# A change to a kernel

A Trainium2 kernel in Tile for eight cores. Each change is traced through the code before it is run; then its result is given, and at the end why.

## The inputs

From the reference program:

~~~python
kernel_name = 'mk_macaron_d1_jaxref_r4_24a286'
~~~

The reference program's inputs, by name, type and shape, before any split over the cores:

~~~text
L0_attn_x: bfloat16 [2, 2048, 256]
L0_attn_Wq: bfloat16 [256, 256]
L0_attn_bq: bfloat16 [256]
L0_attn_Wk: bfloat16 [256, 256]
L0_attn_bk: bfloat16 [256]
L0_attn_Wv: bfloat16 [256, 256]
L0_attn_bv: bfloat16 [256]
L0_attn_Wo: bfloat16 [256, 256]
L0_attn_bo: bfloat16 [256]
L0_ffn_gate_w: bfloat16 [16, 256]
L0_ffn_Wg: bfloat16 [16, 512, 256]
L0_ffn_Wu: bfloat16 [16, 512, 256]
L0_ffn_Wd: bfloat16 [16, 256, 512]
L0_ffn_Ws_g: bfloat16 [512, 256]
L0_ffn_Ws_u: bfloat16 [512, 256]
L0_ffn_Ws_d: bfloat16 [256, 512]
~~~

## The kernel

This version passes the check below. Parts that the changes do not touch are left out, as marked.

~~~python
import numpy as np
import ml_dtypes
import concourse.bass as bass
from concourse import mybir
from concourse.libnrt import (
    PhysicalAddress,
    get_dma_mask_from_physical,
    logical_to_physical_core_id,
)
from concourse.kernels.custom_comms.operand import DstId, remote_transfer
BF = mybir.dt.bfloat16
F32 = mybir.dt.float32
I32 = mybir.dt.int32
U32 = mybir.dt.uint32
U16 = mybir.dt.uint16
I16 = mybir.dt.int16
F16 = mybir.dt.float16
A = mybir.AluOpType
ACTF = mybir.ActivationFunctionType
AX = mybir.AxisListType
PSUM = bass.MemoryType.PSUM
P = 128
NT = 16
D = 256
FF = 512
# ... lines 26 to 30 left out
def input_shard_spec():
    return {
# ... lines 33 to 38 left out
        "L0_ffn_Wg": (G4, None, None),
        "L0_ffn_Wu": (G4, None, None),
        "L0_ffn_Wd": (G4, None, None),
    }
def _consts():
    f = {}
    b = {}
    p = np.arange(P)
    thr = np.zeros((P, ITERS, T), np.float32)
    for k in range(ITERS):
        thr[:, k, :] = np.arange(T) * (2.0 ** (-4 * (k + 1)))
    f["thr"] = thr.reshape(P, -1)
    f["iota16"] = np.tile(np.arange(16, dtype=np.float32), (P, 1))
    f["iota256"] = f["iota16"] * 16
    f["pidx"] = p.astype(np.float32)[:, None]
    ob = np.zeros((P, 1), np.float32)
    for h in range(4):
        ob[32 * h + 16 : 32 * h + 19] = 1.0
    f["onesb"] = ob
    f["ident"] = np.eye(P, dtype=np.float32)
    sel = np.zeros((P, P), np.float32)
    for m in range(P):
        sel[32 * (m // 32) + 16, m] = 1.0
    f["sel"] = sel
    mm = np.zeros((P, 16), np.float32)
    mm[p, p % 16] = 1.0
# ... lines 65 to 71 stand in the diff
    ms = np.zeros((P, P))
    for h in range(4):
        for i in range(16):
            ms[32 * h + i, 32 * h + i] = 1
            ms[32 * h + 16 + i, 32 * h + i] = 1
    b["msum"] = ms
    pq = np.zeros((P, P))
    for h in range(4):
        for i in range(16):
            pq[16 * h + i, 32 * h + i] = 1
# ... lines 82 to 84 left out
    b["permq"] = pq
    lq = np.zeros((P, 32))
    lk = np.zeros((P, 32))
# ... lines 88 to 92 left out
    theta = 1.0 / 10000.0 ** (np.arange(0, 16, 2) / 16.0)
    ang = np.arange(1, 2049)[None, :] * theta[:, None]
    ang = np.concatenate([ang, ang], 0)
    rope = np.concatenate([np.cos(ang), np.sin(ang)], 0).astype(np.float32)
    e = np.zeros((P, 2, P))
    for k in range(2):
        e[8 * k + p // 16, k, p] = 1
    tok = np.tile(np.arange(16)[None, :] * P + p[:, None], (1, 4))
    h = {"spread": e.reshape(P, 2 * P), "tok": tok}
    return f, b, h, rope
def _pack(d, np_dt):
# ... lines 104 to 108 left out
    return off, np.concatenate(cols, 1).astype(np_dt), c
NODE = 128
NOSYNC = mybir.DependencyInfo(mybir.DependencyClass.NoSync, mybir.DependencyReason.SCHED_ONLY)
SYNC = mybir.DependencyInfo(mybir.DependencyClass.Sync, mybir.DependencyReason.DATA)
def _phys(lg, node_id):
    return logical_to_physical_core_id(lg, node_id, trn_type="TRN2")
def exchange(tc, sends, outs, expect, after=(), to=None):
# ... lines 116 to 118 left out
    ) as cc:
        same = [_phys(l, 0) for l in range(NODE)] == [_phys(l, 1) for l in range(NODE)]
        for arm in tc.SwitchCoreId([mybir.EngineType.Pool], n=NODE if same else 4 * NODE):
            nid = arm.node_id_4 & 1
            ps = arm.pa.phys
            lg = next(l for l in range(NODE) if _phys(l, nid) == ps)
            me = lg % 8
            taken = 0
            trs = []
            for dst_rank, dst, src, n in sends(me):
                pd = _phys(lg - me + dst_rank, nid)
# ... lines 130 to 135 left out
                trs.append(
                    remote_transfer(
# ... lines 138 to 140 left out
                        src=src,
                        dst=dst,
                    )
                )
            if trs:
                sent = cc.remote_dma_fused(trs)
                for i in after:
                    tc.add_manual_dep(sent.ins, i.name, SYNC, reason="sends what these accumulate")
            else:
                cc.wait_entry_barrier(synchronizes=[])
            if to is not None and me == to:
                cc.wait_inc(cc.sems[0], expect, acquire=outs)
        if to is None:
            cc.wait_inc(cc.sems[0], expect, acquire=outs)
def kernel(tc, ins, outs):
    nc = tc.nc
    V, S, G, PE, SP = nc.vector, nc.scalar, nc.gpsimd, nc.tensor, nc.sync
    x = ins["L0_attn_x"][0]
    out = outs[0][:].rearrange("b t d -> (b t) d")
    fc, bc, hc, rope = _consts()
    foff, fdat, fn = _pack(fc, np.float32)
    boff, bdat, bn = _pack(bc, ml_dtypes.bfloat16)
# ... lines 163 to 172 stand in the diff
        cst = es.enter_context(tc.tile_pool(name="cst", bufs=1))
        pers = es.enter_context(tc.tile_pool(name="pers", bufs=1))
        x_sb = pers.tile([P, NT, D], BF, name="x_sb", tag="rec")
        xv = x.rearrange("(j p) d -> p j d", p=P)
        SP.dma_start(out=x_sb[:, 0:4], in_=xv[:, 0:4])
# ... lines 178 to 189 stand in the diff
        SP.dma_start(
            out=x_own[:],
            in_=x[bass.ds(own * 512, 512), :].rearrange("(a p) d -> p a d", p=P),
        )
        ch = cst.tile([P, hn], F16, name="ch")
        S.dma_start(out=ch[:], in_=hdram[:])
        def F(k):
            o, n = foff[k]
            return cf[:, o : o + n]
        def B(k):
            o, n = boff[k]
            return cb[:, o : o + n]
# ... lines 202 to 208 stand in the diff
        ones = cst.tile([P, P], BF, name="ones")
        V.memset(ones[:], 1.0)
        wT = es.enter_context(tc.tile_pool(name="wT", bufs=1))
        sm = es.enter_context(tc.tile_pool(name="sm", bufs=2))
        work = es.enter_context(tc.tile_pool(name="work", bufs=2))
        wes = contextlib.ExitStack()
        wst = wes.enter_context(tc.tile_pool(name="wst", bufs=2))
        wsg = wst.tile([P, 4, D], BF, name="wsg", bufs=1)
        wsu = wst.tile([P, 4, D], BF, name="wsu", bufs=1)
        wsd = wst.tile([P, 2, FF], BF, name="wsd", bufs=1)
# ... lines 219 to 235 stand in the diff
            load(SP, wq_sb[:, i], ins["L0_attn_" + n][:])
        bqk = wst.tile([64, 2], BF, name="bqk", bufs=1)
        load(SP, bqk[:, 0:1], ins["L0_attn_bq"][:].unsqueeze(1))
        load(SP, bqk[:, 1:2], ins["L0_attn_bk"][:].unsqueeze(1))
        bv_sb = wst.tile([P, 2], BF, name="bv_sb", bufs=1)
        load(SP, bv_sb[:], ins["L0_attn_bv"][:].rearrange("(k p) -> p k", p=P))
        bo_sb = wst.tile([1, D], BF, name="bo_sb", bufs=1)
        load(SP, bo_sb[:], ins["L0_attn_bo"][:].unsqueeze(0))
        wo_nat = wst.tile([P, 2, D], BF, name="wo_nat", bufs=1)
        load(SP, wo_nat[:], ins["L0_attn_Wo"][:].rearrange("(k p) i -> p k i", p=P))
        tab = [nc.dram_tensor(f"tab{i}", [2048, 264], U16) for i in range(2)]
        accd = [nc.dram_tensor(f"accd{i}", [2048, D], BF) for i in range(2)]
        zero = cst.tile([P, D], BF, name="zero")
        G.memset(zero[:], 0.0)
        for i in range(2):
            SP.dma_start(
                out=accd[i][:].rearrange("(p j) d -> p j d", p=P), in_=zero[:].unsqueeze(1).to_broadcast([P, NT, D])
            )
        wgT = wT.tile([P, 4, 2, FF], BF, name="wgT")
        wuT = wT.tile([P, 4, 2, FF], BF, name="wuT")
        wdT = wT.tile([P, 4, 4, D], BF, name="wdT")
        wsgT = wT.tile([P, 2, FF], BF, name="wsgT")
        wsuT = wT.tile([P, 2, FF], BF, name="wsuT")
        wsdT = wT.tile([P, 4, D], BF, name="wsdT")
        wqkT = wT.tile([P, 2, 2, P], BF, name="wqkT")
        wvT = wT.tile([P, 2, 64], BF, name="wvT")
        woT = wT.tile([P, 4, D], BF, name="woT")
        bqk_pad = wT.tile([P, 2], F32, name="bqk_pad")
        btot = wT.tile([1, D], BF, name="btot")
        gT = wT.tile([P, 2, 20], BF, name="gT")
        gTf = wT.tile([P, 2, 16], F32, name="gTf")
        gs = wT.tile([P, 20], F32, name="gs")
        def rstd_of(var, n):
            sd = sm.tile([P, n], F32, name=f"sd{n}")
            S.activation(out=sd[:], in_=var, func=ACTF.Sqrt, bias=F("eps"), scale=1.0)
            r = sm.tile([P, n], F32, name=f"rstd{n}")
            V.reciprocal(out=r[:], in_=sd[:])
            return r
        def ln_stats(src, n):
            st = sm.tile([P, n, 6], F32, name=f"st{n}")
            mv = sm.tile([P, n, 2], F32, name=f"mv{n}")
            for j in range(n):
                V.bn_stats(out=st[:, j], in_=src[:, j])
                V.bn_aggr(out=mv[:, j], in_=st[:, j])
            r = rstd_of(mv[:, :, 1], n)
# ... lines 281 to 298 stand in the diff
            V.tensor_tensor(out=lg, in0=raw, in1=lg, op=A.subtract)
            mx = sm.tile([P, n], F32, name=f"mx{n}")
            V.tensor_reduce(out=mx[:], in_=lg[:, :, off : off + 16], axis=AX.X, op=A.max)
            V.tensor_tensor(out=lg, in0=lg, in1=bc(mx[:]), op=A.subtract)
            V.tensor_tensor(out=lg, in0=lg, in1=bc(rs), op=A.mult)
            S.activation(out=lg, in_=lg, func=ACTF.Exp)
            sm_ = sm.tile([P, n], F32, name=f"sum{n}")
# ... lines 306 to 315 stand in the diff
                for j0, j1 in ((0, 10), (10, 16)):
                    js = slice(j0, j1)
                    V.tensor_tensor(
                        out=cmp[:, js],
                        in0=sc[:, js].unsqueeze(3).to_broadcast([P, j1 - j0, 4, T]),
                        in1=thr[:].unsqueeze(1).to_broadcast([P, j1 - j0, 4, T]),
# ... lines 322 to 328 stand in the diff
                    op0=A.is_ge, op1=A.mult,
                )
                lo = sm.tile([P, 4], F32, name="lo")
                V.tensor_reduce(out=lo[:], in_=cand[:], axis=AX.X, op=A.max)
                if k + 1 < ITERS:
                    thr = sm.tile([P, 4, T], F32, name="thr")
                    V.tensor_tensor(
                        out=thr[:],
                        in0=lo[:].unsqueeze(2).to_broadcast([P, 4, T]),
                        in1=F("thr")[:, (k + 1) * T : (k + 2) * T].unsqueeze(1).to_broadcast([P, 4, T]),
                        op=A.add,
                    )
            hi = sm.tile([P, 4], F32, name="hi")
            V.tensor_scalar(out=hi[:], in0=lo[:], scalar1=2.0 ** (-4 * ITERS), scalar2=None, op0=A.add)
            scv = sc.rearrange("p j e -> p e j")
            M = sm.tile([P, 4, 2, NT], BF, name="M")
            ge = sm.tile([P, 4, NT], BF, name="ge")
            V.tensor_tensor(out=M[:, :, 0], in0=scv, in1=hi[:].unsqueeze(2).to_broadcast([P, 4, NT]), op=A.is_ge)
            V.tensor_tensor(out=ge[:], in0=scv, in1=lo[:].unsqueeze(2).to_broadcast([P, 4, NT]), op=A.is_ge)
# ... lines 348 to 350 left out
            V.tensor_tensor_scan(out=run[:], data0=F("half"), data1=mf, initial=0.0, op0=A.mult, op1=A.add)
            cs = ps.tile([P, P], F32, tag="e", bufs=2, name="cs")
            PE.matmul(cs[:], B("trim1"), mf, start=True, stop=False)
            PE.matmul(cs[:], ones[:], run[:], start=False, stop=True)
            rank = sm.tile([P, 4, 2, NT], F32, name="rank")
            V.tensor_tensor(out=rank[:].rearrange("p e c j -> p (e c j)"), in0=cs[:], in1=mf, op=A.mult)
            pos = sm.tile([P, 4, NT], I16, name="pos")
            V.scalar_tensor_tensor(out=pos[:], in0=rank[:, :, 0], scalar=-1.0, in1=rank[:, :, 1], op0=A.add, op1=A.add)
            return pos
        def route(ps, pos, e0):
            pf = pos[:, e0 : e0 + 2].rearrange("p e j -> p (e j)")
# ... lines 362 to 364 left out
            hot = work.tile([P, 2, 16, 32], F16, name="hot", bufs=2)
# ... lines 366 to 369 left out
            Bl = work.tile([P, 16, 32], F16, name="Bl", bufs=2)
            V.tensor_tensor(
                out=Bl[:], in0=hot[:, 1], in1=H("tok")[:, 0:32].unsqueeze(1).to_broadcast([P, 16, 32]), op=A.mult
            )
            t16 = ps.tile([16, 2, 16], F32, tag="e", bufs=2, name="t16")
            for e in range(2):
                for j in range(NT):
                    c = 16 * e + j
                    PE.matmul(t16[:, e], hot[:, 0, :, c], Bl[:, :, c], start=(j == 0), stop=(j == NT - 1))
            t16s = sm.tile([16, 32], F16, name="t16s")
            V.tensor_copy(out=t16s[:], in_=t16[:].rearrange("p a b -> p (a b)"))
            sp = ps.tile([P, 2, 32], F32, tag="e", bufs=2, name="sp")
            for k in range(2):
                PE.matmul(sp[:, k], H("spread")[0:16, k * P : k * P + P], t16s[:], start=True, stop=True)
            pr = sm.tile([P, 4, 16], F32, name="pr")
            V.tensor_tensor(
                out=pr[:], in0=sp[:].rearrange("p k (c b) -> p (k c) b", b=16),
                in1=F("maskm").unsqueeze(1).to_broadcast([P, 4, 16]), op=A.mult,
            )
            idx = sm.tile([P, 2, 2], I32, name="idx", bufs=4)
# ... lines 390 to 397 stand in the diff
                idx, routed = route(ps, pos, e0)
                idxs += [idx[:, :, 0:1], idx[:, :, 1:2]]
                for e in range(2):
                    for k in range(2):
                        t = work.tile([P, 264], U16, name="xg", bufs=8)
                        G.indirect_dma_start(
                            out=t[:], out_offset=None, in_=tab[stage][:],
                            in_offset=bass.IndirectOffsetOnAxis(ap=idx[:, k, e : e + 1].bitcast(U32), axis=0),
                        )
                        xg.append(t)
            def glu(xT, wg, wu, n, hname, behind=None):
                h = work.tile([P, 4, n], BF, name=hname, tag="h", bufs=2)
                step = 512 // n
                for f0 in range(0, 4, step):
                    gp = ps.tile([P, step, n], F32, tag="g", bufs=2, name="gp")
                    up = ps.tile([P, step, n], F32, tag="u", bufs=2, name="up")
                    for w, o in ((wg, gp), (wu, up)):
                        for f in range(step):
                            for kd in range(2):
                                mm = PE.matmul(
                                    o[:, f], w[:, kd, (f0 + f) * P : (f0 + f + 1) * P], xT[:, kd],
                                    start=(kd == 0), stop=(kd == 1),
                                )
                                if behind is not None:
                                    tc.add_manual_dep(mm.ins, behind.name, NOSYNC, reason="fills the wait for the rows")
                    ga = work.tile([P, step, n], BF, name="ga", bufs=3)
                    S.activation(out=ga[:], in_=gp[:], func=ACTF.Gelu)
                    V.scalar_tensor_tensor(
# ... lines 426 to 442 stand in the diff
                for kd in range(2):
                    for k in range(2):
                        PE.transpose(tp[:, kd, k * P : k * P + P], xg[2 * e + k][:, kd * P : kd * P + P].bitcast(BF), ident)
                xgT = work.tile([P, 2, 256], BF, name="xgT")
                V.tensor_copy(out=xgT[:], in_=tp[:])
                h = glu(xgT, wgT[:, e], wuT[:, e], 256, "he")
# ... lines 449 to 455 stand in the diff
                    S.activation(out=eo[:], in_=o[:, k], func=ACTF.Copy, scale=w)
                    sd = G.indirect_dma_start(
                        out=accd[stage][:], out_offset=bass.IndirectOffsetOnAxis(ap=idxs[e][:, k].bitcast(U32), axis=0),
                        in_=eo[:], in_offset=None, compute_op=A.add,
                    ).ins
                    if k == 1:
                        tc.declare_no_dep(sd, scat[-1], reason="the two halves of one expert's slots hold different tokens")
# ... lines 463 to 468 stand in the diff
                return [
                    (b0 + w, rec[:, me % 4], accd[stage][512 * w : 512 * w + 512, :].rearrange("(a p) d -> p a d", p=P), 4)
                    for w in range(4)
                ]
            exchange(tc, sends, [rec[:]], 16, scat[-2:])
            res = pers.tile([P, 4, D], F32, name="res")
            for a2 in range(2):
                o = ps.tile([P, 2, D], F32, tag="e", bufs=2, name="rs")
                for s in range(4):
                    PE.matmul(
                        o[:].rearrange("p a d -> p (a d)"), ident,
                        rec[:, s, 2 * a2 : 2 * a2 + 2].rearrange("p a d -> p (a d)"),
                        start=(s == 0), stop=(s == 3),
                    )
                V.tensor_tensor(out=res[:, 2 * a2 : 2 * a2 + 2], in0=o[:], in1=acc[:, 2 * a2 : 2 * a2 + 2], op=A.add)
            return res
        with tc.tile_pool(name="ps1", bufs=1, space=PSUM) as ps, tc.tile_pool(name="f1", bufs=1) as f1:
# ... lines 486 to 497 stand in the diff
                for kd in range(2):
                    for j in range(4):
                        PE.transpose(t[:, kd, j * P : j * P + P], x_sb[:, 4 * q + j, kd * P : kd * P + P], ident)
                xT = work.tile([P, 2, 512], BF, name="xT")
                S.copy(out=xT[:], in_=t[:])
                for j in range(4):
                    for kd in range(2):
                        PE.matmul(raw[:, 4 * q + j], xT[:, kd, j * P : j * P + P], gT[:, kd], start=(kd == 0), stop=(kd == 1))
            mv, rs, nm = ln_stats(x_sb, NT)
            lg = f1.tile([P, NT, 20], F32, name="lg")
            softmax16(lg[:], raw[:], mv[:, :, 0], gs[:], rs[:], NT, 20, 4)
# ... lines 509 to 573 stand in the diff
                V.tensor_scalar(
                    out=xn1[:, a], in0=x1[:, a], scalar1=rs1[:, a : a + 1], scalar2=nm1[:, a : a + 1], op0=A.mult, op1=A.add
                )
            t = ps.tile([P, 2, 512], BF, tag="tr", bufs=2, name="xt")
            for kd in range(2):
                for a in range(4):
                    PE.transpose(t[:, kd, a * P : a * P + P], xn1[:, a, kd * P : kd * P + P], ident)
            xn1T = pers.tile([P, 2, 512], BF, name="xn1T")
            S.copy(out=xn1T[:], in_=t[:])
        wes.close()
        xall = pers.tile([P, 4, 2, 512], BF, name="xall", tag="part")
# ... lines 585 to 593 left out
        recy = pers.tile([P, 4, 512], BF, name="recy")
        with tc.tile_pool(name="at", bufs=1) as at:
            ropet = work.tile([P, 2048], F32, name="ropet", tag="st", bufs=1)
            for h in range(4):
                SP.dma_start(out=ropet[32 * h : 32 * h + 32], in_=rdram[:])
            Qt = at.tile([P, 2048], BF, name="Qt")
            Kt = at.tile([P, 2048], BF, name="Kt")
            Vt = at.tile([P, NT, 4, 32], BF, name="Vt")
            V.memset(Vt[:], 1.0)
            yT = at.tile([P, 4, 512], BF, name="yT")
            def qkv(ps, o, wide, parts=(0, 1, 2)):
                tb = slice(o * 512, o * 512 + 512)
                for i in parts:
                    if i == 2:
                        tv = ps.tile([P, 4, 64], F32, tag="O", bufs=2, name="tv")
                        for a in range(4):
                            for kd in range(2):
                                PE.matmul(tv[:, a], xall[:, o, kd, a * P : a * P + P], wvT[:, kd], start=(kd == 0), stop=(kd == 1))
# ... lines 612 to 615 left out
                    dst = (Qt, Kt)[i]
                    if wide:
                        t3 = ps.tile([P, 3, 512], F32, tag="S", bufs=2, name="pj")
# ... lines 619 to 621 left out
                    for kd in range(2):
                        PE.matmul(t, wqkT[:, i, kd], xall[:, o, kd], start=(kd == 0), stop=(kd == 1))
                    tr = at.tile([P, 512], BF, name="qkr", bufs=3)
                    V.scalar_tensor_tensor(
                        out=tr[:], in0=t, scalar=bqk_pad[:, i : i + 1], in1=ropet[:, tb], op0=A.add, op1=A.mult,
# ... lines 627 to 629 left out
                    PE.matmul(t2, B("msum"), tr[:], start=True, stop=True)
                    if i == 1:
                        V.tensor_scalar(out=dst[:, tb], in0=t2, scalar1=F("onesb"), scalar2=None, op0=A.add)
                    elif wide:
                        S.copy(out=dst[:, tb], in_=t2)
                    else:
                        V.tensor_copy(out=dst[:, tb], in_=t2)
# ... lines 637 to 644 left out
            def attention(ps, order, before):
                final = order[-1]
                def emit_s(Q, g):
                    t = ps.tile([P, 3, 512], F32, tag="S", bufs=2, name="St")
                    for n, bank in enumerate(g):
                        for kt, h, off, c0, w in bank:
                            PE.matmul(
# ... lines 652 to 655 left out
                    wd = g[0][-1][2] + g[0][-1][4]
                    S.activation(out=p[:, 0 : len(g), 0:wd], in_=t[:, 0 : len(g), 0:wd], func=ACTF.Exp, scale=0.25)
# ... lines 658 to 662 left out
                    for off, ns in offs.items():
                        v = p[:, ns[0] : ns[-1] + 1, off : off + P]
                        V.tensor_tensor(
                            out=v, in0=v, in1=B("tri").unsqueeze(1).to_broadcast([P, len(ns), P]), op=A.mult
                        )
                    return [(bank, p[:, n]) for n, bank in enumerate(g)]
                def norm(Q, O, c):
# ... lines 670 to 675 left out
                    V.tensor_tensor(out=yT[:, Q, cs], in0=O[:, cs], in1=rd[:], op=A.mult)
                def emit_pv(Q, quad, O, first):
                    for i in range(len(quad[0][0])):
                        for bank, p in quad:
                            kt, h, off, c0, w = bank[i]
                            PE.matmul(
# ... lines 682 to 684 left out
                    kt, _, _, _, w = quad[0][0][0]
# ... lines 686 to 690 left out
                def flush(keep):
                    while len(pend) >= 4 + keep:
                        emit_pv(pend[0][0], [(b_, p_) for _, b_, p_, _ in pend[:4]], pend[0][3], False)
                        del pend[:4]
                for Q in order:
# ... lines 696 to 705 left out
            def guard(ps):
                n2 = ps.tile([P, 512], F32, tag="O", bufs=2, name="n2")
                for c in range(4):
                    for t, w, i in ((Qt, "lq", 0), (Kt, "lk", 1)):
                        sq = at.tile([P, 512], BF, name="sq", bufs=2)
                        V.tensor_tensor(out=sq[:], in0=t[:, c * 512 : c * 512 + 512], in1=t[:, c * 512 : c * 512 + 512], op=A.mult)
                        PE.matmul(n2[32 * c : 32 * c + 32], B(w), sq[:], start=(i == 0), stop=(i == 1), skip_group_check=True)
# ... lines 713 to 715 left out
                PE.transpose(nt[:], nm_[:], F("ident"))
# ... lines 717 to 719 left out
                V.tensor_tensor(out=n4[:], in0=n8[:, 0:4], in1=n8[:, 4:8], op=A.mult)
# ... lines 721 to 723 left out
            def true_max():
                with tc.tile_pool(name="psm", bufs=1, space=PSUM) as ps:
                    red = at.tile([P, 64, 4], F32, name="red")
                    V.memset(red[:], -1e30)
                    for h in range(4):
                        for qt in range(NT):
                            for c in range(qt // 4 + 1):
                                n = min(4, qt + 1 - 4 * c) * P
                                t = ps.tile([P, 512], F32, tag="m", bufs=4, name="mt")
                                PE.matmul(
# ... lines 734 to 736 left out
                                if c == qt // 4:
                                    V.scalar_tensor_tensor(
                                        out=t[:, n - P : n], in0=B("ut"), scalar=-1e30, in1=t[:, n - P : n], op0=A.mult, op1=A.add
# ... lines 740 to 743 left out
                    V.tensor_scalar(out=mneg[:], in0=mneg[:], scalar1=-1.0, scalar2=None, op0=A.mult)
                    for i in range(3):
# ... lines 746 to 749 left out
                        PE.transpose(t[:], hb[:], ident)
                        hs_ = at.tile([64, P], BF, name="hs_", bufs=1)
                        V.tensor_copy(out=hs_[:], in_=t[:])
                        for h in range(4):
                            SP.dma_start(
                                out=Qt[32 * h + 16 + i : 32 * h + 17 + i, :].rearrange("o (a b) -> o a b", a=NT), in_=hs_[16 * h : 16 * h + 16, :]
                            )
            with tc.tile_pool(name="ps3", bufs=1, space=PSUM) as ps:
# ... lines 758 to 772 left out
            with tc.If(bad):
                true_max()
                with tc.tile_pool(name="ps5", bufs=1, space=PSUM) as ps:
# ... lines 776 to 782 left out
        with tc.tile_pool(name="ps4", bufs=1, space=PSUM) as ps, tc.tile_pool(name="f2", bufs=1) as f2:
            x2 = pers.tile([P, 4, D], F32, name="x2")
            for a2 in range(2):
                o = ps.tile([P, 2, D], F32, tag="e", bufs=2, name="wo")
                for a in range(2):
                    for s in range(4):
                        PE.matmul(
                            o[:, a], recy[:, s, (2 * a2 + a) * P : (2 * a2 + a + 1) * P], woT[:, s], start=(s == 0), stop=(s == 3)
                        )
                V.tensor_tensor(out=x2[:, 2 * a2 : 2 * a2 + 2], in0=o[:], in1=x1[:, 2 * a2 : 2 * a2 + 2], op=A.add)
            x2T = f2.tile([P, 2, 512], F32, name="x2T")
            x2t = [ps.tile([P, 512], F32, tag="tr", bufs=2, name="x2t") for _ in range(2)]
            for a in range(4):
                for kd in range(2):
                    PE.transpose(x2t[kd][:, a * P : a * P + P], x2[:, a, kd * P : kd * P + P], F("ident"))
            V.tensor_copy(out=x2T[:, 0], in_=x2t[0][:])
            S.copy(out=x2T[:, 1], in_=x2t[1][:])
            lp = ps.tile([P, 4, 16], F32, tag="e", bufs=2, name="lp")
            for a in range(4):
                for kd in range(2):
                    PE.matmul(lp[:, a], x2T[:, kd, a * P : a * P + P], gTf[:, kd], start=(kd == 0), stop=(kd == 1))
            mv2, rs2, nm2 = ln_stats(x2, 4)
            lg2 = f2.tile([P, 4, 16], F32, name="lg2")
            softmax16(lg2[:], lp[:], mv2[:, :, 0], gs[:, 4:20], rs2[:], 4, 16, 0)
            scs = pers.tile([P, 4, 4, 4], F32, name="scs")
            scored = V.tensor_copy(out=scs[:], in_=lg2[:].rearrange("p a (w e) -> p w a e", w=4)).ins
            scr = pers.tile([P, 4, 4, 4], F32, name="scr")
            xr = pers.tile([P, 4, 4, D], BF, name="xr", tag="rec")
            xn2b = pers.tile([P, 4, D], BF, name="xn2b")
            for a in range(4):
                if a < 2:
                    i_ = V.tensor_scalar(
                        out=xn2b[:, a], in0=x2[:, a], scalar1=rs2[:, a : a + 1], scalar2=nm2[:, a : a + 1], op0=A.mult, op1=A.add
                    )
                else:
                    i_ = S.activation(
                        out=xn2b[:, a], in_=x2[:, a], func=ACTF.Identity, scale=rs2[:, a : a + 1], bias=nm2[:, a : a + 1]
                    )
                tc.add_manual_dep(i_.ins, scored.name, NOSYNC, reason="the scores are sent first")
# ... lines 822 to 827 left out
                [scr[:]],
                16,
            )
            exchange(
                tc,
                lambda me: [
                    (me - me % 4 + w, xr[:, me % 4].rearrange("p a d -> p (a d)"), xn2b[:].rearrange("p a d -> p (a d)"), 4)
                    for w in range(4)
                ],
# ... lines 837 to 855 stand in the diff
            ov = out.rearrange("(r a p) d -> p r a d", r=8, p=P)
            SP.dma_start(out=ov[:, 0], in_=yb[:].rearrange("p (a d) -> p a d", d=D))
            for r in range(1, 8):
                eng = (SP, S)[r % 2]
                eng.dma_start(out=ov[:, r], in_=yall[:, r].rearrange("p (a d) -> p a d", d=D))
~~~

## The check

Each version is built for the chip and then run in the instruction-level simulator with its race detector on. The run must end, and the outputs must be finite and agree with the reference within bounds. A version can fail by a data race, a semaphore race, a deadlock, NaN or inf, wrong values, a read of memory that it has not written, or a refusal by the build. The simulator fills memory that was never written with NaN and refuses most reads of bytes that still belong to an earlier tile. Tile gives a tile its slot at its first write; tiles of one tag take their slots in the order in which the code first writes them, while other ready work may be reordered; a deadlock over slots is found when the kernel is built.

## Change 1, to the kernel above

~~~diff
--- before.py
+++ after.py
@@ -65,7 +65,6 @@
     f["maskm"] = mm
     f["eps"] = np.full((P, 1), EPS, np.float32)
     f["half"] = (np.arange(P) % 32 > 0).astype(np.float32)[None, :].repeat(P, 0)
-    b["ident"] = np.eye(P)
     b["trim1"] = -(p[:, None] > p[None, :]).astype(np.float32)
     b["ut"] = (p[:, None] < p[None, :]).astype(np.float32)
     b["tri"] = (p[:, None] <= p[None, :]).astype(np.float32)
@@ -163,10 +162,12 @@
     hoff, hdat, hn = _pack(hc, np.float16)
     hdram = nc.inline_tensor(hdat, name="cst_h")
     fdram = nc.inline_tensor(fdat, name="cst_f")
+    idram = nc.inline_tensor(np.eye(P).astype(ml_dtypes.bfloat16), name="cst_i")
     bdram = nc.inline_tensor(bdat, name="cst_b")
     rdram = nc.inline_tensor(rope, name="cst_rope")
     pid = SP.partition_id()
     own = SP.snap(pid % 4)
+    own_g = G.snap(G.partition_id() % 4)
     import contextlib
     es = contextlib.ExitStack()
     with es:
@@ -178,12 +179,14 @@
         S.dma_start(out=x_sb[:, 4:8], in_=xv[:, 4:8])
         SP.dma_start(out=x_sb[:, 8:12], in_=xv[:, 8:12])
         xload = S.dma_start(out=x_sb[:, 12:16], in_=xv[:, 12:16]).ins
-        cb = cst.tile([P, bn], BF, name="cb")
-        G.dma_start(out=cb[:], in_=bdram[:])
+        idb = cst.tile([P, P], BF, name="idb")
+        G.dma_start(out=idb[:], in_=idram[:])
         g_sb = cst.tile([20, D], BF, name="g_sb")
         gw = ins["L0_ffn_gate_w"]
         G.dma_start(out=g_sb[4:20], in_=gw[:])
-        SP.dma_start(out=g_sb[0:4], in_=gw[bass.ds(own * 4, 4), :])
+        G.dma_start(out=g_sb[0:4], in_=gw[bass.ds(own_g * 4, 4), :])
+        cb = cst.tile([P, bn], BF, name="cb")
+        S.dma_start(out=cb[:], in_=bdram[:])
         cf = cst.tile([P, fn], F32, name="cf")
         S.dma_start(out=cf[:], in_=fdram[:])
         x_own = pers.tile([P, 4, D], BF, name="x_own")
@@ -202,7 +205,7 @@
         def H(k):
             o, n = hoff[k]
             return ch[:, o : o + n]
-        ident = B("ident")
+        ident = idb[:]
         iox = cst.tile([P, 2, 16, 32], I16, name="iox")
         for i, k in enumerate(("iota256", "iota16")):
             G.tensor_copy(out=iox[:, i], in_=F(k).unsqueeze(2).to_broadcast([P, 16, 32]))
@@ -219,17 +222,17 @@
         def load(eng, out, in_):
             d = eng.dma_start(out=out, in_=in_)
             tc.add_manual_dep(d.ins, xload.name, SYNC, reason="the token rows come first")
-        load(G, wsg[:], ins["L0_ffn_Ws_g"][:].rearrange("(f p) d -> p f d", p=P))
-        load(G, wsu[:], ins["L0_ffn_Ws_u"][:].rearrange("(f p) d -> p f d", p=P))
-        load(G, wsd[:], ins["L0_ffn_Ws_d"][:].rearrange("(k p) f -> p k f", p=P))
+        load(SP, wsg[:], ins["L0_ffn_Ws_g"][:].rearrange("(f p) d -> p f d", p=P))
+        load(SP, wsu[:], ins["L0_ffn_Ws_u"][:].rearrange("(f p) d -> p f d", p=P))
+        load(SP, wsd[:], ins["L0_ffn_Ws_d"][:].rearrange("(k p) f -> p k f", p=P))
         wge, wue, wde = [], [], []
         for e in range(4):
-            a = wst.tile([P, 4, D], BF, name="wg", bufs=2)
-            load(G, a[:], ins["L0_ffn_Wg"][e].rearrange("(f p) d -> p f d", p=P))
-            b_ = wst.tile([P, 4, D], BF, name="wu", bufs=2)
-            load(G, b_[:], ins["L0_ffn_Wu"][e].rearrange("(f p) d -> p f d", p=P))
-            c_ = wst.tile([P, 2, FF], BF, name="wd", bufs=2)
-            load(G, c_[:], ins["L0_ffn_Wd"][e].rearrange("(k p) f -> p k f", p=P))
+            a = wst.tile([P, 4, D], BF, name="wg", bufs=4)
+            load(SP, a[:], ins["L0_ffn_Wg"][e].rearrange("(f p) d -> p f d", p=P))
+            b_ = wst.tile([P, 4, D], BF, name="wu", bufs=4)
+            load(SP, b_[:], ins["L0_ffn_Wu"][e].rearrange("(f p) d -> p f d", p=P))
+            c_ = wst.tile([P, 2, FF], BF, name="wd", bufs=4)
+            load(SP, c_[:], ins["L0_ffn_Wd"][e].rearrange("(k p) f -> p k f", p=P))
             wge.append(a), wue.append(b_), wde.append(c_)
         wq_sb = wst.tile([64, 3, D], BF, name="wq_sb", bufs=1)
         for i, n in enumerate(("Wq", "Wk", "Wv")):
@@ -281,18 +284,24 @@
             nm = sm.tile([P, n], F32, name=f"nm{n}")
             V.scalar_tensor_tensor(out=nm[:], in0=mv[:, :, 0], scalar=-1.0, in1=r[:], op0=A.mult, op1=A.mult)
             return mv, r, nm
-        def transpose_w2(ps, src, dst, eng):
+        def chain(after, inst):
+            if after is not None:
+                tc.add_manual_dep(inst.ins, after.name, NOSYNC, reason="PE takes the work in this order")
+            return inst.ins
+        def transpose_w2(ps, src, dst, eng, after=None):
             t = ps.tile([P, 2, FF], BF, tag="tr", bufs=2, name="trt")
             for kd in range(2):
                 for f in range(4):
-                    PE.transpose(t[:, kd, f * P : f * P + P], src[:, f, kd * P : kd * P + P], ident)
+                    after = chain(after, PE.transpose(t[:, kd, f * P : f * P + P], src[:, f, kd * P : kd * P + P], ident))
             eng(dst, t[:])
-        def transpose_wd(ps, src, dst, eng):
+            return after
+        def transpose_wd(ps, src, dst, eng, after=None):
             t = ps.tile([P, 4, D], BF, tag="tr", bufs=2, name="trt")
             for f in range(4):
                 for kd in range(2):
-                    PE.transpose(t[:, f, kd * P : kd * P + P], src[:, kd, f * P : f * P + P], ident)
+                    after = chain(after, PE.transpose(t[:, f, kd * P : kd * P + P], src[:, kd, f * P : f * P + P], ident))
             eng(dst, t[:])
+            return after
         def softmax16(lg, raw, mean, g_sum, rs, n, width, off):
             bc = lambda t: t.unsqueeze(2).to_broadcast([P, n, width])
             V.tensor_tensor(out=lg, in0=bc(mean), in1=g_sum.unsqueeze(1).to_broadcast([P, n, width]), op=A.mult)
@@ -306,10 +315,11 @@
             V.tensor_reduce(out=sm_[:], in_=lg[:, :, off : off + 16], axis=AX.X, op=A.add)
             V.reciprocal(out=sm_[:], in_=sm_[:])
             V.tensor_tensor(out=lg, in0=lg, in1=bc(sm_[:]), op=A.mult)
-        def topk(ps, sc):
+        def topk(ps, sc, between):
             thr = sm.tile([P, 4, T], F32, name="thr")
             lo = sm.tile([P, 4], F32, name="lo")
             V.tensor_copy(out=thr[:], in_=F("thr")[:, 0:T].unsqueeze(1).to_broadcast([P, 4, T]))
+            mm = None
             for k in range(ITERS):
                 cnt = ps.tile([P, 4 * T], F32, tag="e", bufs=2, name="cnt")
                 cmp = work.tile([P, NT, 4, T], BF, name="cmp")
@@ -322,7 +332,11 @@
                         op=A.is_ge,
                     )
                     for j in range(j0, j1):
-                        PE.matmul(cnt[:], ones[:], cmp[:, j].rearrange("p e t -> p (e t)"), start=(j == 0), stop=(j == NT - 1))
+                        i_ = PE.matmul(cnt[:], ones[:], cmp[:, j].rearrange("p e t -> p (e t)"), start=(j == 0), stop=(j == NT - 1))
+                        if between is not None:
+                            mm = chain(mm, i_)
+                if between is not None:
+                    mm = between(k, mm)
                 cand = sm.tile([P, 4, T], F32, name="cand")
                 V.scalar_tensor_tensor(
                     out=cand[:], in0=cnt[:].rearrange("p (e t) -> p e t", e=4), scalar=255.5, in1=thr[:],
@@ -390,8 +404,8 @@
             with nc.allow_low_precision("a sum with one nonzero term"):
                 last = V.tensor_reduce(out=idx[:].rearrange("p k e -> p (k e)"), in_=pr[:], axis=AX.X, op=A.add)
             return idx, last.ins
-        def ffn(ps, stage, sc, xoT, base, x2f=None):
-            pos = topk(ps, sc)
+        def ffn(ps, stage, sc, xo_late, base, between=None, idle=None):
+            pos = topk(ps, sc, between)
             xg = []
             idxs = []
             for e0 in (0, 2):
@@ -426,17 +440,6 @@
                         out=h[:, f0 : f0 + step], in0=ga[:], scalar=0.5, in1=up[:], op0=A.mult, op1=A.mult
                     )
                 return h
-            hs = glu(xoT, wsgT, wsuT, 512, "hs", routed)
-            acc = pers.tile([P, 4, D], F32, name="acc")
-            for a2 in range(2):
-                o = ps.tile([P, 2, D], F32, tag="e", bufs=2, name="so")
-                for a in range(2):
-                    for f in range(4):
-                        PE.matmul(
-                            o[:, a], hs[:, f, (2 * a2 + a) * P : (2 * a2 + a + 1) * P], wsdT[:, f],
-                            start=(f == 0), stop=(f == 3),
-                        )
-                V.tensor_tensor(out=acc[:, 2 * a2 : 2 * a2 + 2], in0=o[:], in1=base[:, 2 * a2 : 2 * a2 + 2], op=A.add)
             scat = []
             for e in range(4):
                 tp = ps.tile([P, 2, 256], BF, tag="tr", bufs=2, name="tp")
@@ -449,7 +452,7 @@
                 o = ps.tile([P, 2, D], F32, tag="e", bufs=2, name="eop")
                 for k in range(2):
                     for f in range(4):
-                        PE.matmul(o[:, k], h[:, f, k * P : k * P + P], wdT[:, e, f], start=(f == 0), stop=(f == 3))
+                        lastmm = PE.matmul(o[:, k], h[:, f, k * P : k * P + P], wdT[:, e, f], start=(f == 0), stop=(f == 3)).ins
                 for k in range(2):
                     w = xg[2 * e + k][:, 256:264].bitcast(F32)[:, e : e + 1]
                     eo = work.tile([P, D], BF, name="eo", bufs=4)
@@ -463,6 +466,19 @@
                     for o_ in scat[2 * e - 2 : 2 * e] if e else []:
                         tc.add_manual_dep(sd, o_.name, SYNC, reason="accumulates after the previous expert")
                     scat.append(sd)
+            hs = glu(xo_late(), wsgT, wsuT, 512, "hs", lastmm)
+            acc = pers.tile([P, 4, D], F32, name="acc")
+            for a2 in range(2):
+                o = ps.tile([P, 2, D], F32, tag="e", bufs=2, name="so")
+                for a in range(2):
+                    for f in range(4):
+                        PE.matmul(
+                            o[:, a], hs[:, f, (2 * a2 + a) * P : (2 * a2 + a + 1) * P], wsdT[:, f],
+                            start=(f == 0), stop=(f == 3),
+                        )
+                V.tensor_tensor(out=acc[:, 2 * a2 : 2 * a2 + 2], in0=o[:], in1=base[:, 2 * a2 : 2 * a2 + 2], op=A.add)
+            if idle is not None:
+                idle()
             rec = pers.tile([P, 4, 4, D], BF, name="rec", tag="rec")
             def sends(me):
                 b0 = me - me % 4
@@ -486,12 +502,12 @@
             g0 = ps.tile([P, 2, 20], BF, tag="tr", bufs=2, name="g0")
             for kd in range(2):
                 PE.transpose(g0[:, kd], g_sb[:, kd * P : kd * P + P], ident[0:20, 0:20])
-            V.tensor_copy(out=gT[:], in_=g0[:])
-            V.tensor_copy(out=gTf[:], in_=g0[:, :, 4:20])
+            S.copy(out=gT[:], in_=g0[:])
+            S.copy(out=gTf[:], in_=g0[:, :, 4:20])
             g1 = ps.tile([P, 20], F32, tag="e", bufs=2, name="g1")
             for kd in range(2):
                 PE.matmul(g1[:], ones[:], gT[:, kd], start=(kd == 0), stop=(kd == 1))
-            V.tensor_copy(out=gs[:], in_=g1[:])
+            S.copy(out=gs[:], in_=g1[:])
             raw = ps.tile([P, NT, 20], F32, tag="e", bufs=2, name="raw")
             for q in range(4):
                 t = ps.tile([P, 2, 512], BF, tag="tr", bufs=2, name="xt")
@@ -509,65 +525,75 @@
             tabs = work.tile([P, NT, 264], U16, name="tabs", tag="st", bufs=1)
             V.tensor_copy(out=tabs[:, :, 256:264].bitcast(F32), in_=lg[:, :, 0:4])
             for j in range(NT):
-                S.activation(
-                    out=tabs[:, j, 0:256].bitcast(BF), in_=x_sb[:, j], func=ACTF.Identity, scale=rs[:, j : j + 1], bias=nm[:, j : j + 1]
+                o_ = tabs[:, j, 0:256].bitcast(BF)
+                if j % 2:
+                    G.tensor_scalar(out=o_, in0=x_sb[:, j], scalar1=rs[:, j : j + 1], scalar2=nm[:, j : j + 1], op0=A.mult, op1=A.add)
+                else:
+                    S.activation(out=o_, in_=x_sb[:, j], func=ACTF.Identity, scale=rs[:, j : j + 1], bias=nm[:, j : j + 1])
+            SP.dma_start(out=tab[0][:].rearrange("(j p) c -> p j c", p=P), in_=tabs[:])
+            sc_copy = lambda o, i: S.copy(out=o, in_=i)
+            todo = []
+            for e in range(4):
+                todo += [
+                    (transpose_w2, wge[e], wgT[:, e]), (transpose_w2, wue[e], wuT[:, e]), (transpose_wd, wde[e], wdT[:, e]),
+                ]
+            todo += [(transpose_w2, wsg, wsgT[:]), (transpose_w2, wsu, wsuT[:]), (transpose_wd, wsd, wsdT[:])]
+            def between(k, after):
+                for _ in range((1, 2, 2, 2, 2, 2)[k]):
+                    f, src, dst = todo.pop(0)
+                    after = f(ps, src, dst, sc_copy, after)
+                return after
+            def xno_late():
+                while todo:
+                    f, src, dst = todo.pop(0)
+                    f(ps, src, dst, sc_copy)
+                xno = f1.tile([P, 4, D], U16, name="xno")
+                SP.dma_start(
+                    out=xno[:], in_=tab[0][bass.ds(own * 512, 512), 0:256].rearrange("(a p) d -> p a d", p=P)
                 )
-            SP.dma_start(out=tab[0][:].rearrange("(j p) c -> p j c", p=P), in_=tabs[:])
-            mvo, rso, nmo = ln_stats(x_own, 4)
-            xno = f1.tile([P, 4, D], BF, name="xno")
-            for a in range(4):
-                V.tensor_scalar(
-                    out=xno[:, a], in0=x_own[:, a], scalar1=rso[:, a : a + 1], scalar2=nmo[:, a : a + 1], op0=A.mult, op1=A.add
-                )
-            t = ps.tile([P, 2, 512], BF, tag="tr", bufs=2, name="xt")
-            for kd in range(2):
-                for a in range(4):
-                    PE.transpose(t[:, kd, a * P : a * P + P], xno[:, a, kd * P : kd * P + P], ident)
-            xnoT = f1.tile([P, 2, 512], BF, name="xnoT")
-            S.copy(out=xnoT[:], in_=t[:])
-            sc_copy = lambda o, i: S.copy(out=o, in_=i)
-            transpose_w2(ps, wsg, wsgT[:], sc_copy)
-            transpose_w2(ps, wsu, wsuT[:], sc_copy)
-            transpose_wd(ps, wsd, wsdT[:], sc_copy)
-            for e in range(4):
-                transpose_w2(ps, wge[e], wgT[:, e], sc_copy)
-                transpose_w2(ps, wue[e], wuT[:, e], sc_copy)
-                transpose_wd(ps, wde[e], wdT[:, e], sc_copy)
-            x1 = ffn(ps, 0, lg[:, :, 0:4], xnoT[:], x_own)
-            for i in range(2):
-                t = ps.tile([P, 2, P], F32, tag="e", bufs=2, name="wqp")
+                t = ps.tile([P, 2, 512], BF, tag="tr", bufs=2, name="xt")
                 for kd in range(2):
-                    PE.matmul(t[:, kd], wq_sb[:, i, kd * P : kd * P + P], B("permq")[0:64], start=True, stop=True)
-                S.copy(out=wqkT[:, i], in_=t[:])
-            t = ps.tile([P, 2, 64], F32, tag="e", bufs=2, name="wvp")
-            for kd in range(2):
-                PE.matmul(t[:, kd], wq_sb[:, 2, kd * P : kd * P + P], ident[0:64, 0:64], start=True, stop=True)
-            S.copy(out=wvT[:], in_=t[:])
-            t = ps.tile([P, 2], F32, tag="e", bufs=2, name="bqp")
-            PE.matmul(t[:], B("permq")[0:64], bqk[:], start=True, stop=True)
-            V.tensor_copy(out=bqk_pad[:], in_=t[:])
-            wop = wst.tile([P, 2, 16, 32], BF, name="wop", bufs=1)
-            V.memset(wop[:], 0.0)
-            V.tensor_copy(out=wop[:, :, :, 0:16], in_=wo_nat[:].rearrange("p k (h i) -> p k h i", i=16))
-            for s in range(4):
-                t = ps.tile([P, D], BF, tag="tr", bufs=2, name="wot")
-                for k in range(2):
-                    PE.transpose(t[:, k * P : k * P + P], wop[:, k, 4 * s : 4 * s + 4].rearrange("p h i -> p (h i)"), ident)
-                S.copy(out=woT[:, s], in_=t[:])
-            wnT = wst.tile([P, 2, D], BF, name="wnT", bufs=1)
-            t = ps.tile([P, 2, D], BF, tag="tr", bufs=2, name="wnt")
-            for ki in range(2):
-                for ko in range(2):
-                    PE.transpose(t[:, ki, ko * P : ko * P + P], wo_nat[:, ko, ki * P : ki * P + P], ident)
-            S.copy(out=wnT[:], in_=t[:])
-            t = ps.tile([1, D], F32, tag="e", bufs=2, name="btp")
-            for ki in range(2):
-                PE.matmul(t[:], bv_sb[:, ki : ki + 1], wnT[:, ki], start=(ki == 0), stop=(ki == 1))
-            V.tensor_tensor(out=btot[:], in0=t[:], in1=bo_sb[:], op=A.add)
-            t = ps.tile([P, D], F32, tag="e", bufs=2, name="btb")
-            PE.matmul(t[:], ones[0:1, :], btot[:], start=True, stop=True)
+                    for a in range(4):
+                        PE.transpose(t[:, kd, a * P : a * P + P], xno[:, a, kd * P : kd * P + P].bitcast(BF), ident)
+                xnoT = f1.tile([P, 2, 512], BF, name="xnoT")
+                S.copy(out=xnoT[:], in_=t[:])
+                return xnoT[:]
             btb = pers.tile([P, D], F32, name="btb")
-            S.copy(out=btb[:], in_=t[:])
+            def attention_weights():
+                for i in range(2):
+                    t = ps.tile([P, 2, P], F32, tag="e", bufs=2, name="wqp")
+                    for kd in range(2):
+                        PE.matmul(t[:, kd], wq_sb[:, i, kd * P : kd * P + P], B("permq")[0:64], start=True, stop=True)
+                    S.copy(out=wqkT[:, i], in_=t[:])
+                t = ps.tile([P, 2, 64], F32, tag="e", bufs=2, name="wvp")
+                for kd in range(2):
+                    PE.matmul(t[:, kd], wq_sb[:, 2, kd * P : kd * P + P], ident[0:64, 0:64], start=True, stop=True)
+                S.copy(out=wvT[:], in_=t[:])
+                t = ps.tile([P, 2], F32, tag="e", bufs=2, name="bqp")
+                PE.matmul(t[:], B("permq")[0:64], bqk[:], start=True, stop=True)
+                V.tensor_copy(out=bqk_pad[:], in_=t[:])
+                wop = wst.tile([P, 2, 16, 32], BF, name="wop", bufs=1)
+                V.memset(wop[:], 0.0)
+                V.tensor_copy(out=wop[:, :, :, 0:16], in_=wo_nat[:].rearrange("p k (h i) -> p k h i", i=16))
+                for s in range(4):
+                    t = ps.tile([P, D], BF, tag="tr", bufs=2, name="wot")
+                    for k in range(2):
+                        PE.transpose(t[:, k * P : k * P + P], wop[:, k, 4 * s : 4 * s + 4].rearrange("p h i -> p (h i)"), ident)
+                    S.copy(out=woT[:, s], in_=t[:])
+                wnT = wst.tile([P, 2, D], BF, name="wnT", bufs=1)
+                t = ps.tile([P, 2, D], BF, tag="tr", bufs=2, name="wnt")
+                for ki in range(2):
+                    for ko in range(2):
+                        PE.transpose(t[:, ki, ko * P : ko * P + P], wo_nat[:, ko, ki * P : ki * P + P], ident)
+                S.copy(out=wnT[:], in_=t[:])
+                t = ps.tile([1, D], F32, tag="e", bufs=2, name="btp")
+                for ki in range(2):
+                    PE.matmul(t[:], bv_sb[:, ki : ki + 1], wnT[:, ki], start=(ki == 0), stop=(ki == 1))
+                V.tensor_tensor(out=btot[:], in0=t[:], in1=bo_sb[:], op=A.add)
+                t = ps.tile([P, D], F32, tag="e", bufs=2, name="btb")
+                PE.matmul(t[:], ones[0:1, :], btot[:], start=True, stop=True)
+                S.copy(out=btb[:], in_=t[:])
+            x1 = ffn(ps, 0, lg[:, :, 0:4], xno_late, x_own, between, attention_weights)
             mv1, rs1, nm1 = ln_stats(x1, 4)
             xn1 = f1.tile([P, 4, D], BF, name="xn1")
             for a in range(4):
@@ -837,19 +863,21 @@
                 [xr[:]],
                 16,
             )
-            t = ps.tile([P, 2, 512], BF, tag="tr", bufs=2, name="xt")
-            for kd in range(2):
-                for a in range(4):
-                    PE.transpose(t[:, kd, a * P : a * P + P], xn2b[:, a, kd * P : kd * P + P], ident)
-            xn2Tb = f2.tile([P, 2, 512], BF, name="xn2Tb")
-            S.copy(out=xn2Tb[:], in_=t[:])
+            def xn2_late():
+                t = ps.tile([P, 2, 512], BF, tag="tr", bufs=2, name="xt")
+                for kd in range(2):
+                    for a in range(4):
+                        PE.transpose(t[:, kd, a * P : a * P + P], xn2b[:, a, kd * P : kd * P + P], ident)
+                xn2Tb = f2.tile([P, 2, 512], BF, name="xn2Tb")
+                S.copy(out=xn2Tb[:], in_=t[:])
+                return xn2Tb[:]
             t2v = tab[1][:].rearrange("(j p) c -> p j c", p=P)
             SP.dma_start(out=t2v[:, :, 0:256], in_=xr[:].rearrange("p o a d -> p (o a) d").bitcast(U16))
             sc2 = scr[:].rearrange("p o a e -> p (o a) e")
             S.dma_start(out=t2v[:, :, 256:264], in_=sc2.bitcast(U16))
             yall = work.tile([P, 8, 4 * D], BF, name="yall", tag="st", bufs=1)
             V.memset(yall[:], 0.0)
-            y = ffn(ps, 1, sc2, xn2Tb[:], x2)
+            y = ffn(ps, 1, sc2, xn2_late, x2)
             yb = pers.tile([P, 4 * D], BF, name="yb")
             V.tensor_copy(out=yb[:], in_=y[:].rearrange("p a d -> p (a d)"))
             exchange(tc, lambda me: [(0, yall[:, me], yb[:], 8)] if me else [], [yall[:]], 7 * 8, to=0)
~~~

### Trace

1. The hunks in diff order, without judgement.
 - `b["ident"]` leaves the packed bf16 constants; `idram` is a new inline tensor.
 - `own_g` is a GpSimd register.
 - `idb` [128,128] bf16 is loaded on G; `g_sb[0:4]` moves from SP to G; the `cb` load moves to S; `ident = idb[:]`.
 - The shared and expert weight loads move from G to SP; tags `wg`, `wu`, `wd` go from 2 slots to 4.
 - `chain` is new; `transpose_w2` and `transpose_wd` take and return a PE instruction.
 - `topk` takes `between` and calls it once per iteration, after the `cnt` matmuls.
 - `ffn` takes `xo_late`, `between`, `idle`; the shared expert moves behind the four routed experts; `lastmm` is new.
 - `gT`, `gTf`, `gs` copies go from V to S.
 - The `tabs` rows alternate between G and S; `todo`, `between`, `xno_late` and `attention_weights` replace inline blocks; `xno` is read back from `tab[0]`.
 - Stage 1 gets `xn2_late`.

2. Identity and constants. Does every `ident` reader see written bytes? `idb` is wholly written by `G.dma_start(out=idb[:], in_=idram[:])` in bf16, and `ident[0:20, 0:20]` slices it as before. `F("ident")` is a separate fp32 key and stays. The printed uses of `B(...)` name permq, msum, tri, trim1, ut, lq, lk and none names ident. This closes.

3. Gate rows. `g_sb[4:20]` and `g_sb[0:4]` are disjoint partitions, both on G. `own_g` comes from G's own partition id modulo 4, so rows 4*own_g to 4*own_g+3 are the ones SP fetched. Neither load casts. No fault here.

4. Weight tiles. Each `wg`, `wu`, `wd` tile is 4*256*2 = 2048 bytes per partition. Two more slots for three tags is 12 KiB. With four slots and four tiles per tag, no load waits for a release, so a slot cycle between SP and PE through `wst` cannot arise. A full space total cannot be formed from the printed lines; the growth stands beside roughly 208 KiB usable per partition.

5. `tabs` rows. Odd j runs `G.tensor_scalar` on SBUF operands with fp32 [P,1] scalars from `rs` and `nm`, and no PSUM is touched, which the Trainium skill forbids GpSimd. Even j is the former S form. Columns 0:256 of all 16 rows are still covered, and columns 256:264 come from V. The value is x*rs+nm in both forms.

6. `xno`. Is the read-back the right data? `tab[0]` row j*128+p holds token j*128+p; `own * 512` with `(a p)` gives tokens own*512 + a*128 + p, matching `x_own`. Both transfers are on SP, and the skill's DMA page says one queue does not order a read behind a write. The dependence is on the DRAM tensor `tab[0]`, the same one that the gathers need, and Tile tracks it. In the element view, U16 bitcast to bf16 keeps the count. It closes by that dependence.

7. The chain and slots of `tr` and `e`. Trip k=0: `cnt` takes an `e` slot, 16 matmuls are chained, then one `trt` takes a `tr` slot with 8 chained transposes, evacuated by S. Trip k=1: 16 matmuls, two `trt`. A third `trt` needs an S copy of an earlier one, which waits only on PE work already issued. `cnt` is released by the V reads, which do not wait for later PE work. The edges run forward in code order. No cycle follows.

8. What `between` has transposed when the experts run. The list is built as
 `for e in range(4): todo += [ (transpose_w2, wge[e], ...), (transpose_w2, wue[e], ...), (transpose_wd, wde[e], wdT[:, e]) ]`,
 so indices 0 to 11 are expert weights; index 3e+2 is `wdT[:, e]`. Indices 12 to 14 are the shared weights, for 15 in all. `between` pops `(1, 2, 2, 2, 2, 2)[k]`. Running it: k=0 takes index 0; k=1 takes 1, 2; k=2 takes 3, 4; k=3 takes 5, 6; k=4 takes 7, 8; k=5 takes 9, 10. The total is 11. Index 9 is `wge[3]`, index 10 is `wue[3]`. Index 11, `transpose_wd` of `wde[3]` into `wdT[:, 3]`, is still in the list.

9. Does ITERS, whose line is left out, change this? The tuple has six entries: a smaller ITERS pops fewer than 11, and a larger one is an index error while the kernel is traced. In no case is index 11 popped inside `topk`.

10. Is the rest popped before expert 3 reads? The remaining `while todo:` stands in `xno_late`, and `ffn` calls it at `hs = glu(xo_late(), wsgT, wsuT, 512, "hs", lastmm)`, after the whole `for e in range(4)` loop. For e=0 to 2 the loop reads indices 2, 5, 8, all written. For e=3, `glu` reads `wgT[:, 3]` and `wuT[:, 3]`, written at k=5. Then `PE.matmul(o[:, k], h[:, f, k * P : k * P + P], wdT[:, e, f], ...)` reads `wdT[:, 3, f]`, f = 0 to 3, for k = 0 and 1. No earlier line writes those 4*256*2 = 2048 bytes per partition: `wdT` is allocated in `wT` with no memset, and the only other writers fill indices 0, 1, 2.

11. Could scheduling place the write first? Dependencies follow the traced order: the read comes first in code, so the later copy into `wdT[:, 3]` is a write after read and is held behind the matmuls. The read meets unwritten SBUF on every schedule. The simulator's fill there is NaN, which would travel through `eo` into `accd[0]` if the read itself is not refused.

12. Remaining places. The shared weights, indices 12 to 14, are popped before `glu` reads `wsgT`. `attention_weights` runs before `btb` and `wqkT` are used. In stage 1 `between` is None and all weights are in place; `xn2b` is written before `xn2_late` transposes it. Each is clean.

13. Forecast. The one fault is certain on every schedule: expert 3 of the first FFN multiplies by a `wdT[:, 3]` that nothing has yet written. The first event is the read of never-written memory; NaN is its consequence and the nearest alternative label.

Verdict before the run: it reads memory that it has not written, or goes out of bounds (chance of passing: 3 in 100).

### Result

The version read memory that it had not written, or went out of bounds.

~~~text
concourse.bass_interp.WorkerFailure: Worker process crashed during simulation: 1 (exit code 1), 2 (exit code 1), 3 (exit code 1), 4 (exit code 1), 5 (exit code 1), 6 (exit code 1), 7 (exit code 1), 8 (exit code 1)
Worker 1 raised RuntimeError: Attempt to read data for sbuf tensor wdT_188 (id: 38) accessed memory that's uninitialized
(The other workers' errors are in this exception's `raised`, and on stderr.)
~~~

## Trying a fix

Steps 8 to 10 found this fault: worker 1's `wdT_188` (id 38) is `wdT`, likely its part `wdT[:, 3]`, list index 11. A repair can pop 12 entries inside `topk`; the first count in `between` supplies the missing one and keeps the interleaving.

~~~diff
--- before.py
+++ after.py
@@ -540,5 +540,5 @@
             todo += [(transpose_w2, wsg, wsgT[:]), (transpose_w2, wsu, wsuT[:]), (transpose_wd, wsd, wsdT[:])]
             def between(k, after):
-                for _ in range((1, 2, 2, 2, 2, 2)[k]):
+                for _ in range((2, 2, 2, 2, 2, 2)[k]):
                     f, src, dst = todo.pop(0)
                     after = f(ps, src, dst, sc_copy, after)
~~~

Six calls now pop indices 0 to 11, so every expert's three weights are written before the expert loop; the three shared weights are still popped in `xno_late`. This rests on ITERS likely being six. The first trip now takes both `tr` slots, released by ScalarE copies that wait only on earlier PE work. SBUF use is unchanged. A later fault in the moved blocks, hidden by the early stop, is the remaining risk. Chance of passing: 88 in 100.

The patched version passed the check.

The run confirms that 12 pops ahead of the expert loop suffice; the patched version was not run on a chip. The patch cures the fault and gives up only the lighter first trip: eight more chained transposes follow its counts. Six trips was a guess at a left-out line; the pass and the six-entry tuple bear it out. Expert entries left over could instead be drained between `topk` and that loop.

## Why change 1 failed

A dependency follows the order in which the code traces the accesses: a write traced after a read is held behind it and cannot supply it. Before the change all expert transposes stood ahead of the call of `ffn`, so every read found its write already traced.

A chip would be harmed too (not run): the code order makes the matmul read whatever bytes the slot holds, so the first FFN's output would rest on bytes that no earlier instruction of the kernel wrote.

The trace in hindsight. The forecast was right, and by the real cause. Steps 8 to 10 decided it, and they hold. Step 11 left refusal and NaN both open; the run settled it as a refused read. All eight workers exited with code 1, and the errors of the other seven are not printed. The message names `wdT` but not the part; the patch moves only the transpose into `wdT[:, 3]` ahead of the expert loop, and its pass bears out that this part was the one. Step 9 rested on the left-out value of `ITERS` but covered it from the tuple; the pass of the patched version needs at least six iterations, and a six-entry tuple that was built allows at most six. Step 4 formed no full space total, and step 7 argued the slots without one; both versions were built and simulated, so neither space nor a slot cycle stopped them.

To carry over. When inline work is turned into a list that is drained in portions, add up the portions drained ahead of each reader and check that they include every entry which that reader needs. A final drain helps only the readers that stand after it in the code.
